# A change to a kernel

A Trainium2 kernel in raw Bass. Each change is traced through the code before it is run; then its result is given, and at the end why.

## The inputs

From the reference program:

~~~python
kernel_name = 'mk_gnn_ffn_d2_gnn_r32_cc86c4'
~~~

The reference program's inputs, by name, type and shape:

~~~text
x: float32 [256, 512]
src: int32 [4352]
dst: int32 [4352]
edge_attr_512: float32 [4352, 512]
L0_gnn_W: float32 [512, 512]
L0_gnn_b: float32 [512]
L0_gnn_diffusion_weights: float32 [4]
L0_ffn_Wr: float32 [512, 4]
L0_ffn_br: float32 [4]
L0_ffn_Wgate: float32 [4, 512, 4]
L0_ffn_bgate: float32 [4, 4]
L0_ffn_W1: float32 [16, 512, 64]
L0_ffn_W3: float32 [16, 512, 64]
L0_ffn_W2: float32 [16, 64, 512]
L1_gnn_path_coeffs: float32 [64]
L1_gnn_path_indices: int32 [64, 3]
L1_ffn_controller: float32 [512, 16, 4]
L1_ffn_f1: float32 [512, 16, 4, 32]
L1_ffn_f2: float32 [16, 4, 32, 512]
~~~

## The kernel

This version passes the check below. Parts that the changes do not touch are left out, as marked.

~~~python
import concourse.bass as bass
from concourse import mybir
from contextlib import ExitStack
def graph_and_experts(nc, x, src, dst, edge, gnn_w, gnn_b, diff_w, wr, br, wgate, bgate,
                      w1, w3, w2, coef, paths, ctrl, f1, f2, out):
    F32, BF16, I32 = mybir.dt.float32, mybir.dt.bfloat16, mybir.dt.int32
    ALU, ACT, AX = mybir.AluOpType, mybir.ActivationFunctionType, mybir.AxisListType
    P = 128
    N, D = x.shape
    H = N // P
    KC = D // P
    E = src.shape[0]
    T = E // P
    NP = coef.shape[0]
    U = 32
    NS = D // U
    G = wr.shape[1]
    EX = wgate.shape[1]
    HC = w2.shape[0] // P
    STEPS = diff_w.shape[0] - 1
    TG = 16
    NG = N // TG
    ES = ctrl.shape[1]
    FC = f2.shape[0] // P
    EQ = ES // FC
    FE = P // EQ
    PH = P // TG
    ROWQ = 4
    RQ = P // ROWQ
    EQX = EX // ROWQ
    QF = FC // EQ
    GR = 32 // TG
    NR = P // 32
    BLOCKS = [10, 14, 10]
    FIRST = [0, 10, 24]
    KEPT = [8, 6, 4]
    PT = 4
    PE_TILES = BLOCKS[0]
    PT2 = [k - PT for k in KEPT]
    ROW_PATHS = -(-NP // 3)
    COL_PATHS = -(-NP // 6)
    assert NS ** 6 <= 2 ** 24
    LEAD, REST_LEAD = 6, 11
    NB = len(BLOCKS)
    QT = -(-PE_TILES // 4)
    BMAX = max(BLOCKS)
    LATE = FIRST[2]
    SLOTS = 12
    OWN_SLOTS, XN_SLOTS, PART_SLOTS = 5, 2, 3
    DR = 5
    BEHIND = 14
    DIRECT = [16, 16, 0]
    SPLIT = 5
    OH_A, OH_B = 5, 9
    assert sum(BLOCKS) == T and STEPS == 3
    with ExitStack() as ctx:
        def sb(name, shape, dt=F32):
            return ctx.enter_context(nc.sbuf_tensor(name, shape, dt))
        def sem(name):
            return ctx.enter_context(nc.semaphore(name))
        psum = ctx.enter_context(nc.psum_tensor("psum", [P, 8 * 512], F32))
        bank = [psum[:, i * 512:(i + 1) * 512] for i in range(8)]
        def path_sums(k):
            return psum[:, 4 * 512:].rearrange("p (s e) -> p s e", e=PT * U)[:, bass.ds(k, 1), :].rearrange("p o e -> p (o e)")
        def more_sums(b, k):
            n = PT2[b] * U
            return psum[:, 0:NS * n].rearrange("p (s e) -> p s e", e=n)[:, bass.ds(k, 1), :].rearrange("p o e -> p (o e)")
        xs = sb("xs", [P, H, D])
        xn = sb("xn", [P, H, D])
        edges = sb("edges", [P, T, D])
        src_t = sb("src_t", [P, H, PE_TILES * P], BF16)
        xn_rows = nc.dram_tensor("xn_rows", [N, D], F32, kind="Internal").ap()
        big = sb("big", [P, (2 * BLOCKS[0] + BLOCKS[1] + BLOCKS[1] - KEPT[1]) * D + T * N // 2 + 2 * T + 3 * NP])
        prod = sb("prod", [P, OWN_SLOTS, BMAX, U])
        dst_oh = sb("dst_oh", [P, DR, N])
        xparts = sb("xparts", [P, 3, H, D], BF16)
        ident = sb("ident", [P, P])
        iota_b = sb("iota_b", [P, N], BF16)
        node_id = sb("node_id", [P, H])
        zero_b = sb("zero_b", [P, P], BF16)
        coef_b = sb("coef_b", [P, NP])
        path_w = sb("path_w", [1, ROW_PATHS + 2 * COL_PATHS], I32)
        idx_f = sb("idx_f", [P, 2, T])
        stats = sb("stats", [P, H, 6])
        mv = sb("mv", [P, H, 2])
        rstd = sb("rstd", [P, H])
        root = sb("root", [P, H + 1])
        eps = sb("eps", [P, 1])
        small = prod[:].rearrange("p s t u -> p (s t u)")
        def extra_slots(room, n):
            return room[:, 0:n * BMAX * U].rearrange("p (s t u) -> p s t u", s=n, u=U)
        slots = [prod[:, i] for i in range(OWN_SLOTS)]
        for room, n in ((xn[:].rearrange("p h d -> p (h d)"), XN_SLOTS),
                        (xparts[:].rearrange("p k h d -> p (k h d)").bitcast(F32), PART_SLOTS),
                        (src_t[:].rearrange("p h n -> p (h n)").bitcast(F32), SLOTS - OWN_SLOTS - XN_SLOTS - PART_SLOTS)):
            slots += [extra_slots(room, n)[:, i] for i in range(n)]
        def slot(n):
            return slots[n % SLOTS]
        def direct(b, p):
            return p < DIRECT[b]
        def carve(base, dt_size=4):
            at = [0]
            flat = base
            def take(shape, dt=F32):
                n = 1
                for s in shape:
                    n *= s
                words = n if dt != BF16 else (n + 1) // 2
                v = flat[:, at[0]:at[0] + words]
                at[0] += words
                assert at[0] <= flat.shape[1], (at[0], flat.shape)
                if dt != F32:
                    v = v.bitcast(dt)
                names = "abcd"[:len(shape)]
                if len(shape) > 1:
                    v = v.rearrange(f"p ({' '.join(names)}) -> p {' '.join(names)}",
                                    **{c: s for c, s in zip(names, shape)})
                return v
            return take
        take = carve(big[:, :])
        w_sb = take([KC, D])
        w1_sb = take([KC, w1.shape[1]])
        w3_sb = take([KC, w3.shape[1]])
        w2_sb = take([HC, D])
        src_oh = take([T, N], BF16)
        take = carve(big[:, :])
        x1g = [take([BLOCKS[0], D]), take([BLOCKS[1], D])]
        late_sums = take([BLOCKS[1] - KEPT[1], D])
        sum_room = [take([BLOCKS[0], D]), late_sums]
        dst_ohb = take([T, N], BF16)
        idx_i = take([2, T], I32)
        path_i = take([NP, 3], I32)[0:1]
        kept_sums = [sum_room[0][:, 0:KEPT[0], :], x1g[1][:, 0:KEPT[1], :], sum_room[0][:, 0:KEPT[2], :]]
        rest_sums = [sum_room[0][:, KEPT[0]:, :], sum_room[1], sum_room[0][:, KEPT[2]:, :]]
        take = carve(x1g[1][:, KEPT[1]:, :].rearrange("p t f -> p (t f)"))
        sum_parts = take([SPLIT, 3, D], BF16)
        late = edges[:, LATE:T, :].rearrange("p t f -> p (t f)")
        take = carve(late)
        xnT = take([KC, N])
        bias_b = take([D])
        eye = take([H, N])
        adj = take([H, N])
        cur = take([H, D])
        cmat = take([H, N])
        link_b = take([H, N], BF16)
        rsum = take([H, 1])
        rinv = take([H, 1])
        w0sum = take([H, 1])
        series, series2 = (xparts[:, k].rearrange("p h d -> p (h d)").bitcast(F32).rearrange("p (h n) -> p h n", h=H)
                           for k in range(2))
        src_bc = carve(small)([PE_TILES * P], BF16)
        rest = carve(small)([H, D])
        take = carve(late)
        take([KC, N])
        hT = take([HC, N])
        gate = [take([N]), take([N])]
        twT = take([N])
        spread = take([HC * P])[:, 0:EQX * (HC * P // EX)].rearrange("p (e n) -> p e n", e=EQX)
        src_b = take([T], BF16)
        ident_b = take([P], BF16)
        dw_b = take([STEPS + 1])
        route_bias = take([G + EX])
        tw_sb = take([H * EX])
        w_cat = take([KC, G + EX])
        take = carve(edges[:, 0:LATE, :].rearrange("p t f -> p (t f)"))
        f1_sb = take([KC, f1.shape[1]])
        f2_lo = take([6, D])
        ctrl_sb = take([KC, ES])
        f2_hi = carve(late)([FC - 6, D])
        take = carve(big[:, :])
        set_of, row_sets, row_group = take([EQ]), take([P // EQ]), take([PH])
        group_of, pair_of = take([PH]), take([GR])
# ... lines 173 to 185 left out
        def load_words(engine, lo, n):
            regs = [engine.alloc_register(f"{engine.engine.name}_word{load_words.made + i}") for i in range(n)]
            load_words.made += n
            engine.load(regs, path_w[0:1, lo:lo + n])
            return [engine.snap(r, donate=True, min_val=0, max_val=NS ** 6 - 1) for r in regs]
        load_words.made = 0
        def moved(engine, value, top):
            reg = engine.alloc_register(f"{engine.engine.name}_moved{load_words.made}")
            load_words.made += 1
            engine.reg_mov(reg, value)
            return engine.snap(reg, donate=True, min_val=0, max_val=top)
        def move_word(engine, words, i):
            words[i] = moved(engine, words[i], NS ** 6 - 1)
        def column(word, field):
            v = word
            if field:
                v = v // NS ** field
            if field < 5:
                v = v % NS
            return nc.s_assert_within(v, 0, NS - 1,
                                      skip_runtime_bounds_check_because="segment numbers are below the segments")
        def segment(ap, seg):
            return ap.rearrange("p t (s u) -> p t s u", u=U)[:, :, bass.ds(seg, 1), :].rearrange("p t o u -> p t (o u)")
        def first_column(words, p):
            return column(words[p % ROW_PATHS], 2 * (p // ROW_PATHS))
        def out_column(words, p):
            return column(words[p % ROW_PATHS], 2 * (p // ROW_PATHS) + 1)
        def single_column(words, p):
            return column(words[p // 6], p % 6)
        def scatter_order(b):
            tiles = [FIRST[b] + i % BLOCKS[b] for i in range(KEPT[b], KEPT[b] + BLOCKS[b])]
            return [(FIRST[b] + i, t) for i, t in enumerate(tiles)]
        def tile_sums(b, t):
            i = t - FIRST[b]
            return kept_sums[b][:, i, :] if i < KEPT[b] else rest_sums[b][:, i - KEPT[b], :]
        def scatter_paths(b):
            n = BLOCKS[b - 1] if b else 0
            return [1 + i * (NP - 4) // n for i in range(n)]
        scatter_tile = {n: t for b in range(NB) for n, t in scatter_order(b)}
        split_tiles = [t for _, t in scatter_order(NB - 1)][BLOCKS[NB - 1] - SPLIT:]
        def gather_bank(t):
            return bank[(0, 1, 2, 4, 5, 6, 7, 3)[t % 8]]
        def copied_before(t):
            return (t + 1) // 2
        def sum_banks(b):
            return [4, 5, 6, 7] + list(range(PT2[b]))
        def banks_before(b):
            return sum(len(sum_banks(i)) for i in range(b))
        def rows_bank(q, h):
            return bank[(6, 7, 0, 1, 2, 3, 4, 5)[H * q + h]]
        def f2_sb(c):
            return f2_lo[:, c, :] if c < 6 else f2_hi[:, c - 6, :]
# ... lines 238 to 244 left out
        chain = sem("chain")
        var_ready, root_ready = sem("var_ready"), sem("root_ready")
        xn_ready, xnT_ps, xnT_ready = sem("xn_ready"), sem("xnT_ps"), sem("xnT_ready")
# ... lines 248 to 262 left out
        block_ps, block_out = sem("block_ps"), sem("block_out")
        scattered, x3_ready = sem("scattered"), sem("x3_ready")
        half_done = sem("half_done")
# ... lines 266 to 276 left out
        def halves(ap):
            return ap.rearrange("(h p) f -> p h f", p=P)
        def rows(ap):
            return ap.rearrange("(c p) n -> p c n", p=P)
        edge_v = edge.rearrange("(p t) f -> p t f", p=P)
        @block.sync
        def _(sp):
            sp.dma_start(idx_i[:, 0], src.rearrange("(p t) -> p t", p=P)).then_inc(idx_in, 16)
            sp.dma_start(idx_i[:, 1], dst.rearrange("(p t) -> p t", p=P)).then_inc(idx_in, 16)
            sp.dma_start(xs[:], halves(x)).then_inc(x_in, 16)
            sp.dma_start(w_sb, rows(gnn_w)).then_inc(w_in, 16)
            sp.dma_start(bias_b, gnn_b.rearrange("(o n) -> o n", o=1).broadcast_to([P, D])).then_inc(bias_in, 16)
# ... lines 289 to 298 left out
            for b in range(NB - 1):
                t = FIRST[b]
                sp.dma_start(edges[:, t:t + BLOCKS[b], :], edge_v[:, t:t + BLOCKS[b], :]).then_inc(edge_in[b], 16)
            for h in range(H):
                sp.wait_ge(xn_ready, 2 * H + h + 1)
                sp.dma_start(xn_rows[h * P:(h + 1) * P, :], xn[:, h, :]).then_inc(xn_out, 16)
            for i, t in enumerate(range(LATE, T, 2)):
                sp.wait_ge(mults, 20 + 8 * i)
# ... lines 307 to 319 left out
            for h in range(H):
                sp.wait_ge(fin, h + 1)
                sp.dma_start(halves(out)[:, h, :], xs[:, h, :]).then_inc(stored, 16)
            sp.wait_ge(stored, 16 * H)
        @block.gpsimd
        def _(pool):
            def eye_of(ap, base, made_at):
                pool.wait_ge(made, made_at)
                return nc.gpsimd.affine_select(out=ap, in_=ap, compare_op=ALU.not_equal, fill=1.0, base=base,
                                               pattern=[[-1, ap.shape[-1]]], channel_multiplier=1)
            nc.gpsimd.memset(ident[:], 0.0).then_inc(made, 1)
            nc.gpsimd.memset(ident_b, 0.0).then_inc(made, 1)
            nc.gpsimd.memset(eye, 0.0).then_inc(made, 1)
            nc.gpsimd.memset(zero_b[:], 0.0).then_inc(const, 1)
            nc.gpsimd.iota(iota_b[:], pattern=[[1, N]], base=0, channel_multiplier=0,
                           allow_small_or_imprecise_dtypes=True).then_inc(const, 1)
            nc.gpsimd.iota(node_id[:], pattern=[[P, H]], base=0, channel_multiplier=1,
                           allow_small_or_imprecise_dtypes=True).then_inc(const, 1)
            nc.gpsimd.memset(eps[:], 1e-5).then_inc(const, 1)
            eye_of(ident[:], 0, 1).then_inc(const, 1)
            eye_of(ident_b, 0, 2).then_inc(const, 1)
            for h in range(H):
                eye_of(eye[:, h, :], P * h, 3).then_inc(const, 1)
            pool.wait_ge(xn_ready, 2 * H)
            nc.gpsimd.memset(spread, 0.0).then_inc(made, 1)
            for j in range(ROWQ):
# ... lines 346 to 349 left out
            def gather_rows(b):
                if b == 1:
                    pool.wait_ge(xn_out, 16 * H)
                else:
                    pool.wait_ge(mults, NP * (b - 1))
                for i in range(BLOCKS[b]):
                    nc.gpsimd.indirect_dma_start(
                        out=x1g[b % 2][:, i, :], out_offset=None, in_=xn_rows,
                        in_offset=bass.IndirectOffsetOnAxis(ap=idx_i[:, 0, FIRST[b] + i:FIRST[b] + i + 1], axis=0))\
                        .then_inc(row_in[b], 16)
# ... lines 360 to 366 left out
            nc.gpsimd.iota(tie.rearrange("p (g t) -> p g t", t=TG), pattern=[[0, PH], [1, TG]], base=0,
                           channel_multiplier=0, allow_small_or_imprecise_dtypes=True).then_inc(sel_ready, 1)
            se_v = select.rearrange("k (c g e) -> k c g e", g=PH, e=EQ)
            for h in range(H):
# ... lines 371 to 375 left out
        def _(act):
            def root_of_variance(n, h):
                act.wait_ge(var_ready, H * n + h + 1)
                nc.scalar.activation(root[:, h:h + 1], mv[:, h, 1:2], ACT.Sqrt, bias=eps[:]).then_inc(root_ready, 1)
            def copy_xnT(stage, to):
                act.wait_ge(xnT_ps, 2 * stage + 1)
                nc.scalar.activation(to[:, 0:2, :].rearrange("p c n -> p (c n)"), bank[0], ACT.Copy)\
                    .then_inc(xnT_ready, 1)
            act.wait_ge(const, 4)
            def copy_broadcast(lo, hi):
                for q in range(lo, hi):
                    n = min(4, PE_TILES - 4 * q) * P
                    act.wait_ge(bc_ps, q + 1)
                    nc.scalar.activation(src_bc[:, q * 512:q * 512 + n], bank[6 + q % 2][:, 0:n], ACT.Copy)\
                        .then_inc(bc_copied, 1)
# ... lines 391 to 395 left out
            act.wait_ge(xnT_ps, 2)
            nc.scalar.activation(xnT[:, 2:4, :].rearrange("p c n -> p (c n)"), bank[1], ACT.Copy).then_inc(xnT_ready, 1)
            act.wait_ge(xnT_ready, 2)
            for h in range(H):
                act.wait_ge(diff_ps, h + 1)
                nc.scalar.activation(xn[:, h, :], bank[6 + h], ACT.Relu, scale=rinv[:, h, :]).then_inc(relu_done, 1)
            for h in range(H):
                root_of_variance(1, h)
# ... lines 404 to 412 left out
            for h in range(H):
                root_of_variance(2, h)
                act.wait_ge(xn_ready, 2 * H + h + 1)
                nc.scalar.activation(xparts[:, 0, h, :], xn[:, h, :], ACT.Copy).then_inc(part_a, 1)
                act.wait_ge(part_r, 2 * h + 1)
                nc.scalar.activation(xparts[:, 1, h, :], rest[:, h, :], ACT.Copy).then_inc(part_a, 1)
            def copy_gathered(t):
                act.wait_ge(gat_ps, t + 1)
                nc.scalar.activation(x1g[0][:, t, :], gather_bank(t), ACT.Copy).then_inc(gathered, 1)
            def one_hot(n):
                if n >= DR:
                    act.wait_ge(scattered, n - DR + 1)
                nc.scalar.activation(dst_oh[:, n % DR, :], dst_ohb[:, scatter_tile[n], :], ACT.Copy).then_inc(dst_made, 1)
            def scattered_at(n):
                b = max(i for i in range(NB) if FIRST[i] <= n)
                return NP * (b + 1) + scatter_paths(b + 1)[n - FIRST[b]]
            words = []
            def scale(n):
# ... lines 431 to 434 left out
                if p == DIRECT[b]:
                    act.wait_ge(edge_in[b], 16 if b < NB - 1 else 16 * (BLOCKS[b] // 2))
                if b and (p % 6 == 0 or p == DIRECT[b]):
                    move_word(act, words, p // 6)
                act.wait_ge(psums, n + 1 - SLOTS)
                act.wait_ge(sums, n + 1 - SLOTS)
                nc.scalar.activation(slot(n)[:, 0:BLOCKS[b], :],
                                     segment(edges[:, FIRST[b]:FIRST[b] + BLOCKS[b], :], single_column(words, p)),
                                     ACT.Copy, scale=coef_b[:, p:p + 1]).then_inc(scaled, 1)
            def copy_sums(b, lo, hi):
                if b >= 2:
                    act.wait_ge(scattered, FIRST[b - 1])
                for i, q in enumerate(sum_banks(b)[lo:hi], lo):
                    act.wait_ge(block_ps, banks_before(b) + i + 1)
                    if i < PT:
                        nc.scalar.activation(
                            kept_sums[b][:, 0:PT, i * P:(i + 1) * P].rearrange("p t (k u) -> p k t u", u=U),
                            bank[q].rearrange("p (k t u) -> p k t u", t=PT, u=U), ACT.Copy).then_inc(block_out, 1)
                    else:
                        w = D // PT2[b]
                        nc.scalar.activation(
                            kept_sums[b][:, PT:KEPT[b], (i - PT) * w:(i - PT + 1) * w].rearrange("p t (k u) -> p k t u", u=U),
                            bank[q].rearrange("p (k t u) -> p k t u", t=PT2[b], u=U), ACT.Copy).then_inc(block_out, 1)
            act.wait_ge(small_in, 16 * 5)
            act.wait_ge(onehot, 2 * T)
            for n in range(DR):
                one_hot(n)
            for t in range(0, BLOCKS[0], 2):
                copy_gathered(t)
            for n in range(NP * NB):
                b, p = n // NP, n % NP
                if b == 1 and p == 0:
                    copy_sums(0, 0, 8)
                if b == 2 and p == 0:
                    act.wait_ge(scattered, FIRST[1])
                    for i in range(BLOCKS[b] - KEPT[b]):
                        nc.scalar.activation(rest_sums[b][:, i, :], zero_b[:, 0:1].broadcast_to([P, D]), ACT.Copy)\
                            .then_inc(cleared[b], 1)
                for m in range(DR, T - SPLIT):
                    if scattered_at(m - DR) + BEHIND == n:
                        one_hot(m)
                if not direct(b, p):
                    scale(n)
                if b == 2 and p == LEAD - 1:
                    copy_sums(1, 0, PT)
                if b == 2 and p == REST_LEAD - 1:
                    copy_sums(1, PT, 8)
            for m in range(DR, T - SPLIT):
                if scattered_at(m - DR) + BEHIND >= NP * NB:
                    one_hot(m)
            copy_sums(NB - 1, 0, 8)
            act.wait_ge(sums, NP * NB)
            act.wait_ge(block_out, banks_before(NB))
            for i in range(SPLIT + 1):
                if i < SPLIT:
                    nc.scalar.activation(sum_parts[:, i, 0, :], tile_sums(NB - 1, split_tiles[i]), ACT.Copy).then_inc(hi_done, 1)
                if i:
                    act.wait_ge(left_done, i)
                    nc.scalar.activation(sum_parts[:, i - 1, 1, :], tile_sums(NB - 1, split_tiles[i - 1]), ACT.Copy)\
                        .then_inc(mid_done, 1)
            for h in range(H):
                root_of_variance(3, h)
            copy_xnT(2, xnT2)
            for i in range(0, H * NR, 2):
                act.wait_ge(y_ps, i + 1)
                nc.scalar.activation(yT[:, :, :, 8 * i:8 * i + 8].rearrange("p k c n -> p (k c) n"),
                                     bank[i].rearrange("p (a n) -> p a n", n=GR * EQ), ACT.Copy).then_inc(y_even, 1)
            for k in range(2):
                act.wait_ge(hidT_ps, k + 1)
                nc.scalar.activation(hid_bd[:, 8 * k:8 * k + 8, :].rearrange("p c n -> p (c n)"), bank[4 + k], ACT.Copy)\
                    .then_inc(bd_made, 1)
            for q in range(QF):
                act.wait_ge(rows_ps, H * q + 1)
                nc.scalar.activation(made_rows[:, q, 0, :], rows_bank(q, 0), ACT.Copy).then_inc(rows_h0, 1)
        @block.vector
        def _(dve):
            links = [0]
            lns = [0]
            def link(ins):
                links[0] += 1
                ins.then_inc(chain, 1)
                dve.wait_ge(chain, links[0])
            def variance(h):
                link(nc.vector.bn_stats(out=stats[:, h, :], in_=xs[:, h, :]))
                nc.vector.bn_aggr(out=mv[:, h, :], in_=stats[:, h, :]).then_inc(var_ready, 1)
            def normalise(h):
                lns[0] += 1
                dve.wait_ge(root_ready, lns[0])
                link(nc.vector.reciprocal(rstd[:, h:h + 1], root[:, h:h + 1]))
                nc.vector.tensor_scalar(xn[:, h, :], xs[:, h, :], mv[:, h, 0:1], rstd[:, h:h + 1],
                                        ALU.subtract, ALU.mult).then_inc(xn_ready, 1)
            def copy_xnT(stage, to):
                dve.wait_ge(xnT_ps, 2 * stage + 2)
                nc.vector.tensor_copy(to[:, 2:4, :].rearrange("p c n -> p (c n)"), bank[1]).then_inc(xnT_ready, 1)
            def one_hots(lo, hi):
                for t in range(lo, hi):
                    nc.vector.tensor_scalar(src_oh[:, t, :], iota_b[:], idx_f[:, 0, t:t + 1], None, ALU.is_equal)\
                        .then_inc(onehot, 1)
                    nc.vector.tensor_scalar(dst_ohb[:, t, :], iota_b[:], idx_f[:, 1, t:t + 1], None, ALU.is_equal)\
                        .then_inc(onehot, 1)
            dve.wait_ge(idx_in, 32)
            nc.vector.tensor_copy(idx_f[:], idx_i).then_inc(idx_ready, 1)
            nc.vector.tensor_copy(src_b, idx_i[:, 0]).then_inc(idx_ready, 1)
            dve.wait_ge(idx_ready, 2)
            dve.wait_ge(const, 3)
            one_hots(0, OH_A)
            dve.wait_ge(x_in, 16)
            for h in range(H):
                variance(h)
            one_hots(OH_A, OH_B)
            for h in range(H):
                normalise(h)
            one_hots(OH_B, T)
            dve.wait_ge(onehot, 2 * T)
            for h in range(H):
                dve.wait_ge(cnt_ps, 1)
                nc.vector.tensor_scalar(link_b[:, h, :], bank[4 + h][:, 0:N], 0.5, None, ALU.is_gt).then_inc(link_ready, 1)
            def src_one_hots(lo, hi):
                for q in range(lo, hi):
                    n = min(4, PE_TILES - 4 * q) * P
                    dve.wait_ge(bc_copied, q + 1)
                    for h in range(H):
                        nc.vector.tensor_scalar(src_t[:, h, q * 512:q * 512 + n], src_bc[:, q * 512:q * 512 + n],
                                                node_id[:, h:h + 1], None, ALU.is_equal).then_inc(src_made, 1)
# ... lines 559 to 561 left out
            for h in range(H):
                last = nc.vector.scalar_tensor_tensor(out=adj[:, h, :], in0=bank[0][:, h * N:(h + 1) * N], scalar=0.5,
                                                      in1=eye[:, h, :], op0=ALU.is_gt, op1=ALU.add,
                                                      accum_out=rsum[:, h, :])
                last.then_inc(adj_ready, 1)
# ... lines 567 to 572 left out
            dve.wait_ge(h_ps, 1)
            nc.vector.tensor_tensor(cur[:, 0, :], bank[2], bias_b, ALU.add).then_inc(h_ready, 1)
            src_one_hots(1, 2)
            dve.wait_ge(s2_ps, 1)
            for h in range(H):
                nc.vector.scalar_tensor_tensor(out=series2[:, h, :], in0=bank[1][:, h * N:(h + 1) * N], scalar=dw_b[:, 3:4],
                                               in1=series2[:, h, :], op0=ALU.mult, op1=ALU.add).then_inc(series2_ready, 1)
            nc.vector.tensor_scalar(series, adj, dw_b[:, 1:2], None, ALU.mult).then_inc(chain, 1)
            nc.vector.tensor_scalar(w0sum, rsum, dw_b[:, 0:1], None, ALU.mult).then_inc(chain, 1)
# ... lines 582 to 586 left out
            dve.wait_ge(h_ps, 2)
            nc.vector.tensor_tensor(cur[:, 1, :], bank[3], bias_b, ALU.add).then_inc(h_ready, 1)
            src_one_hots(2, 3)
            dve.wait_ge(s3_ps, 1)
# ... lines 591 to 601 left out
            R = H * (1 + G)
            sm = [0]
            def room(n):
                v = small[:, sm[0]:sm[0] + n]
                sm[0] += n
                return v
# ... lines 608 to 620 left out
            def pairs():
                return room(R * G * G).rearrange("p (r i j) -> p r i j", i=G, j=G)
# ... lines 623 to 659 left out
                def part(lo, n):
                    return path_w[:, lo:lo + n].rearrange("o (n k) -> o n k", k=1)
# ... lines 662 to 679 left out
            def hidden(c):
                dve.wait_ge(gated, c + 1)
                nc.vector.tensor_tensor(hT[:, c, :], gate[c % 2], bank[2 + c % 4][:, N:2 * N], ALU.mult).then_inc(hid, 1)
# ... lines 683 to 695 left out
            for h in range(H):
                dve.wait_ge(down_ps, h + 1)
                nc.vector.tensor_tensor(xs[:, h, :], xs[:, h, :], bank[2 + h], ALU.add).then_inc(x2_ready, 1)
                dve.wait_ge(x2_ready, h + 1)
                variance(h)
                normalise(h)
                for k in range(2):
                    dve.wait_ge(part_a, 2 * h + k + 1)
                    dve.wait_ge(xn_ready, 2 * H + h + 1)
                    if k:
                        dve.wait_ge(part_r, 2 * h + 1)
# ... lines 707 to 711 left out
            for t in range(1, BLOCKS[0], 2):
                dve.wait_ge(gat_ps, t + 1)
                nc.vector.tensor_copy(x1g[0][:, t, :], gather_bank(t)).then_inc(gathered_odd, 1)
            dve.wait_ge(gathered_odd, BLOCKS[0] // 2)
            words += [[None] * len(words[0]) for _ in range(1, NB)]
            def multiply(n):
# ... lines 718 to 732 left out
                if direct(b, p):
# ... lines 734 to 736 left out
                    nc.vector.scalar_tensor_tensor(
                        out=v, in0=segment(xg[:, 0:tiles, :], first_column(words[b], p)), scalar=coef_b[:, p:p + 1],
                        in1=segment(edges[:, FIRST[b]:FIRST[b] + tiles, :], i2), op0=ALU.mult, op1=ALU.mult).then_inc(mults, 1)
                    return
                dve.wait_ge(scaled, sum(not direct(*divmod(m, NP)) for m in range(n + 1)))
                nc.vector.tensor_tensor(v, segment(xg[:, 0:tiles, :], first_column(words[b], p)), v, ALU.mult).then_inc(mults, 1)
            def add(n):
                b, p = divmod(n, NP)
                if p == 0:
                    dve.wait_ge(mults, n + 1)
                    dve.wait_ge(cleared[b], 1 if b < NB - 1 else BLOCKS[b] - KEPT[b])
                if n:
                    dve.wait_ge(sums, n)
                v = segment(rest_sums[b], out_column(words[b], p))
                nc.vector.tensor_tensor(v, v, slot(n)[:, KEPT[b]:BLOCKS[b], :], ALU.add).then_inc(sums, 1)
            multiply(0)
            for n in range(NP * NB):
                if n + 1 < NP * NB:
                    multiply(n + 1)
                add(n)
            for i in range(SPLIT + 1):
                if i < SPLIT:
                    v = tile_sums(NB - 1, split_tiles[i])
                    dve.wait_ge(hi_done, i + 1)
                    nc.vector.tensor_tensor(v, v, sum_parts[:, i, 0, :], ALU.subtract).then_inc(left_done, 1)
                if i:
                    dve.wait_ge(mid_done, i)
                    nc.vector.tensor_tensor(sum_parts[:, i - 1, 2, :], tile_sums(NB - 1, split_tiles[i - 1]),
                                            sum_parts[:, i - 1, 1, :], ALU.subtract).then_inc(lo_done, 1)
            dve.wait_ge(mults, NP * NB)
            def fold(to, of, k):
                return nc.vector.tensor_reduce(to.rearrange("p (e o) -> p e o", o=1), of.rearrange("p (a e) -> p e a", e=k), AX.X,
                                               ALU.add)
            def count_runs(to, of, k):
                return nc.vector.tensor_reduce(to.rearrange("p (e o) -> p e o", o=1), of.rearrange("p (e a) -> p e a", e=k), AX.X,
                                               ALU.add)
            link(fold(set_of, ident[:], EQ))
            link(count_runs(row_sets, ident[:], P // EQ))
            link(fold(row_group, row_sets, PH))
            link(count_runs(group_of, ident[:], PH))
            fold(pair_of, group_of, GR).then_inc(row_masks, 1)
            nc.vector.tensor_copy(set_wide.rearrange("p (e f) -> p e f", f=FE),
                                  set_of.rearrange("p (e o) -> p e o", o=1).broadcast_to([P, EQ, FE])).then_inc(row_masks, 1)
            nc.vector.tensor_copy(group_wide.rearrange("p (g t) -> p g t", t=TG),
                                  row_group.rearrange("p (g o) -> p g o", o=1).broadcast_to([P, PH, TG])).then_inc(row_masks, 1)
            for h in range(H):
                dve.wait_ge(half_done, h + 1)
                nc.vector.tensor_tensor(xs[:, h, :], xs[:, h, :], bank[2 + h], ALU.add).then_inc(x3_ready, 1)
                if h:
                    normalise(h - 1)
                dve.wait_ge(x3_ready, h + 1)
                variance(h)
            normalise(H - 1)
            copy_xnT(2, xnT2)
            dve.wait_ge(sel_ready, 3)
            dve.wait_ge(lg_ps, 1)
            link(nc.vector.scalar_tensor_tensor(out=logit, in0=tie, scalar=1e-6 / (TG - 1), in1=bank[4][:, 0:P],
                                                op0=ALU.mult, op1=ALU.add))
            lg = logit.rearrange("p (g t) -> p g t", t=TG)
            tp = top.rearrange("p (g o) -> p g o", o=1)
            link(nc.vector.tensor_reduce(tp, lg, AX.X, ALU.max))
            nc.vector.tensor_tensor(permT.rearrange("p (g t) -> p g t", t=TG), lg, tp.broadcast_to([P, PH, TG]), ALU.is_equal)\
                .then_inc(perm_ready, 1)
            dve.wait_ge(perm_ready, 1)
            nc.vector.tensor_copy(permT_b, permT).then_inc(perm_ready, 1)
            dve.wait_ge(row_masks, 3)
            dve.wait_ge(pt_ps, 1)
            for k in range(GR):
                nc.vector.tensor_scalar(perm_r[:, :, :, k, :].rearrange("p h c e -> p (h c) e"),
                                        bank[5][:, 0:P].rearrange("p (c e) -> p c e", e=EQ), pair_of[:, k:k + 1], None, ALU.mult)\
                    .then_inc(bd_ready, 1)
            for i in range(1, H * NR, 2):
                dve.wait_ge(y_ps, i + 1)
                nc.vector.tensor_copy(yT[:, :, :, 8 * i:8 * i + 8].rearrange("p k c n -> p (k c) n"),
                                      bank[i].rearrange("p (a n) -> p a n", n=GR * EQ)).then_inc(y_odd, 1)
            for h in range(H):
                dve.wait_ge(pf_ps, h + 1)
                nc.vector.tensor_tensor(
                    back[:, h], bank[h].rearrange("p (a n) -> p a n", n=P),
                    group_wide.rearrange("p (a n) -> p a n", a=1).broadcast_to([P, QF, P]), ALU.mult).then_inc(back_ready, 1)
# ... lines 817 to 825 left out
            for h in range(H):
                dve.wait_ge(res_ps, h + 1)
                nc.vector.tensor_tensor(xs[:, h, :], xs[:, h, :], bank[6 + h], ALU.add).then_inc(fin, 1)
        @block.tensor
        def _(pe):
            mm = nc.tensor.matmul
            def keep_warm(to, n):
                for _ in range(n):
                    mm(to[:, 0:N], zero_b[:], iota_b[:], start=True, stop=True)
            def transpose_xn(stage):
                for h in range(H):
                    if stage:
                        keep_warm(bank[5], ((34, 6), (18, 12))[stage - 1][h])
                    pe.wait_ge(xn_ready, H * (stage if stage < 2 else 3) + h + 1)
                    for kc in range(KC):
                        last = nc.tensor.transpose(bank[kc // 2][:, (kc % 2) * N + h * P:(kc % 2) * N + (h + 1) * P],
# ... lines 842 to 849 left out
            def broadcast(q):
                if q >= 2:
                    pe.wait_ge(bc_copied, q - 1)
                for t in range(4 * q, min(4 * q + 4, PE_TILES)):
                    last = mm(bank[6 + q % 2][:, (t % 4) * P:(t % 4 + 1) * P], src_b[:, t:t + 1].broadcast_to([P, P]),
                              ident_b, start=True, stop=True)
                last.then_inc(bc_ps, 1)
            def count(lo, hi):
                for t in range(lo, hi):
                    pe.wait_ge(onehot, 2 * (t + 1))
                    for h in range(H):
                        last = mm(bank[4 + h][:, 0:N], src_oh[:, t, h * P:(h + 1) * P], dst_ohb[:, t, :],
                                  start=t == 0, stop=t == T - 1)
                if hi == T:
                    last.then_inc(cnt_ps, 1)
# ... lines 865 to 871 left out
            def project(h, lo, hi):
                for kc in range(lo, hi):
                    last = mm(bank[2 + h], xnT[:, kc, h * P:(h + 1) * P], w_sb[:, kc, :], start=kc == 0, stop=kc == KC - 1)
                if hi == KC:
                    last.then_inc(h_ps, 1)
            def square(to, left, right, done, ready):
                for h in range(H):
                    for c in range(H):
                        pe.wait_ge(ready, c + 1)
                        last = mm(to[:, h * N:(h + 1) * N], left[:, c, h * P:(h + 1) * P], right[:, c, :],
                                  start=c == 0, stop=c == H - 1)
                last.then_inc(done, 1)
# ... lines 884 to 913 left out
            for c in range(HC):
                if c >= 4:
                    pe.wait_ge(hid, c - 3)
                for n, w in enumerate((w1_sb, w3_sb)):
                    for kc in range(KC):
                        last = mm(bank[2 + c % 4][:, n * N:(n + 1) * N], w[:, kc, c * P:(c + 1) * P], xnT[:, kc, :],
                                  start=kc == 0, stop=kc == KC - 1)
                last.then_inc(up_ps, 1)
                if c == 4:
                    pe.wait_ge(tw_ready, H)
                    for h in range(H):
                        last = nc.tensor.transpose(bank[7][0:EX, h * P:(h + 1) * P], tw_sb[:, h * EX:(h + 1) * EX], ident[:])
                    last.then_inc(twT_ps, 1)
                if c == 5:
                    pe.wait_ge(twT_ready, ROWQ)
                    pe.wait_ge(sel_ready, 1)
                    for i in range(HC // ROWQ):
                        for j in range(ROWQ):
                            last = mm(bank[(0, 1, 6, 7)[j]][:, i * N:(i + 1) * N],
                                      spread[j * RQ:j * RQ + EX, 2 * i:2 * i + 2, :].rearrange("k e n -> k (e n)"),
                                      twT[j * RQ:j * RQ + EX, :], start=True, stop=True)
                            if i == HC // ROWQ - 1:
                                last.then_inc(tw_ps, 1)
            pe.wait_ge(w2_in, 16)
            for h in range(H):
                for c in range(HC):
                    if h == 0 and c % 2 == 0:
                        pe.wait_ge(hid_w, c // 2 + 1)
                    last = mm(bank[2 + h], hT[:, c, h * P:(h + 1) * P], w2_sb[:, c, :], start=c == 0, stop=c == HC - 1)
                last.then_inc(down_ps, 1)
            def gather_part(t, h, k):
                last = mm(gather_bank(t), src_t[:, h, t * P:(t + 1) * P], xparts[:, k, h, :],
                          start=h == 0 and k == 0, stop=h == H - 1 and k == 2)
                if h == H - 1 and k == 2:
                    last.then_inc(gat_ps, 1)
            def gather(t):
                if t % 2 == 0:
                    pe.wait_ge(gathered, copied_before(t - 7))
                else:
                    pe.wait_ge(gathered_odd, (t - 7) // 2)
                for h in range(H):
                    for k in range(3):
                        gather_part(t, h, k)
            def scatter(b, n, t):
                if n == FIRST[b]:
                    pe.wait_ge(sums, NP * (b + 1))
                if t == FIRST[b] or n == 0:
                    pe.wait_ge(block_out, banks_before(b + 1))
                pe.wait_ge(dst_made, n + 1)
                for h in range(H):
                    last = mm(bank[2 + h], dst_oh[:, n % DR, h * P:(h + 1) * P], tile_sums(b, t), start=n == 0, stop=False)
                last.then_inc(scattered, 1)
            def scatter_split(i):
                pe.wait_ge(lo_done, i + 1)
                for h in range(H):
                    for k in range(3):
                        last = mm(bank[2 + h], dst_ohb[:, split_tiles[i], h * P:(h + 1) * P], sum_parts[:, i, k, :],
                                  start=False, stop=i == SPLIT - 1 and k == 2)
                    if i == SPLIT - 1:
                        last.then_inc(half_done, 1)
            pe.wait_ge(src_made, 2 * QT)
            pe.wait_ge(part_a, 2)
            pe.wait_ge(part_r, 2)
            pe.wait_ge(x2_ready, 1)
            for t in range(8):
                if t == 7:
                    pe.wait_ge(x2_ready, H)
                for k in range(3):
                    gather_part(t, 0, k)
            for k in range(3):
                pe.wait_ge((part_a, part_a, part_r)[k], (3, 4, 4)[k])
                for t in range(8):
                    gather_part(t, 1, k)
            for t in range(8, BLOCKS[0]):
                gather(t)
            pe.wait_ge(packed, 3)
            words = load_words(pe, ROW_PATHS + COL_PATHS, COL_PATHS)
            for b in range(NB):
                scatters = scatter_order(b - 1) if b else []
                scatter_at = scatter_paths(b)
                if b == 0:
                    pe.wait_ge(gathered, copied_before(BLOCKS[0]))
                    pe.wait_ge(gathered_odd, BLOCKS[0] // 2)
                for i, q in enumerate(sum_banks(b)):
                    if b:
                        pe.wait_ge(block_out, banks_before(b - 1) + i + 1)
                    mm(bank[q], zero_b[:], dst_ohb[:, 0:2, :].rearrange("p t n -> p (t n)"), start=True, stop=False)
                    for _ in range(2 if b else 0):
                        mm(bank[4][:, 0:N], zero_b[:], iota_b[:], start=False, stop=False, skip_group_check=True)
                for p in range(NP):
                    if b and p % 6 == 0:
# ... lines 1005 to 1007 left out
                    product = slot(NP * b + p)
                    last = mm(path_sums(to), ident[:], product[:, 0:PT].rearrange("p t u -> p (t u)"),
                              start=False, stop=False, skip_group_check=True)
                    if KEPT[b] > PT:
                        last = mm(more_sums(b, to), ident[:], product[:, PT:KEPT[b]].rearrange("p t u -> p (t u)"),
                                  start=False, stop=False, skip_group_check=True)
                    last.then_inc(psums, 1)
                    if KEPT[b] > PT and b and p % 2:
                        mm(bank[4][:, 0:N], zero_b[:], iota_b[:], start=False, stop=False, skip_group_check=True)
                    if p in scatter_at:
                        scatter(b - 1, *scatters[scatter_at.index(p)])
                for q in sum_banks(b):
                    mm(bank[q], zero_b[:], dst_ohb[:, 0:2, :].rearrange("p t n -> p (t n)"), start=False, stop=True).then_inc(block_ps, 1)
            pe.wait_ge(sums, NP * NB)
            for n, t in scatter_order(NB - 1)[:BLOCKS[NB - 1] - SPLIT]:
                scatter(NB - 1, n, t)
            for i in range(SPLIT):
                scatter_split(i)
            transpose_xn(2)
            pe.wait_ge(ctrl_in, 16)
            for kc in range(KC):
                for h in range(H):
                    last = mm(bank[4][h * ES:(h + 1) * ES, 0:P], ctrl_sb[:, kc, :], xnT2[:, kc, h * P:(h + 1) * P],
                              start=kc == 0, stop=kc == KC - 1)
            last.then_inc(lg_ps, 1)
            keep_warm(bank[7], 14)
            pe.wait_ge(perm_ready, 1)
            nc.tensor.transpose(bank[5][:, 0:P], permT, ident[:]).then_inc(pt_ps, 1)
            keep_warm(bank[7], 5)
            pe.wait_ge(bd_ready, GR)
            for h in range(H):
                for kc in range(KC):
                    for r in range(NR):
                        last = mm(bank[NR * h + r][:, kc * P:(kc + 1) * P], xn[32 * r:32 * r + 32, h, kc * P:(kc + 1) * P],
                                  perm_r[32 * r:32 * r + 32, h].rearrange("p c g e -> p (c g e)"), start=True, stop=True)
                        if kc == KC - 1:
                            last.then_inc(y_ps, 1)
            pe.wait_ge(y_even, 1)
            pe.wait_ge(y_odd, 1)
            pe.wait_ge(perm_ready, 2)
            for q in range(QF):
                for h in range(H):
                    last = mm(bank[h][:, q * P:(q + 1) * P], select[h * ES:(h + 1) * ES, q * P:(q + 1) * P],
                              permT_b[h * ES:(h + 1) * ES, :], start=True, stop=True)
                    if q == QF - 1:
                        last.then_inc(pf_ps, 1)
            pe.wait_ge(y_even, 2)
            keep_warm(bank[2], 10)
            pe.wait_ge(y_even, H * NR // 2)
            pe.wait_ge(y_odd, H * NR // 2)
            pe.wait_ge(f1_in, 16 * 2 * KC)
            for k in range(2):
                for i in range(EQ):
                    for kc in range(KC):
                        for j in range(2):
                            c = 8 * k + 2 * i + j
                            last = mm(bank[2 + k][64 * j:64 * j + 64, i * P:(i + 1) * P], yT[:, kc, c, :],
                                      f1_sb[:, kc, c * P:(c + 1) * P], start=kc == 0, stop=kc == KC - 1)
                last.then_inc(in_ps, 1)
            for k in range(2):
# ... lines 1068 to 1070 left out
                for i in range(EQ):
                    last = nc.tensor.transpose(bank[4 + k][:, i * P:(i + 1) * P], hid_x[:, k, i, :], ident[:])
                last.then_inc(hidT_ps, 1)
            keep_warm(bank[6], 2)
# ... lines 1075 to 1090 left out
def kernel(**inputs):
# ... lines 1092 to 1095 left out
    E, D, HID = a["L0_ffn_W1"].shape
# ... lines 1097 to 1107 left out
    args = [nc.dram_tensor(f"in_{k}", v.shape, mybir.dt.from_np(v.dtype), kind="ExternalInput").ap()
            for k, v in arrays.items()]
    out = nc.dram_tensor("out", a["x"].shape, mybir.dt.float32, kind="ExternalOutput").ap()
# ... lines 1111 to 1114 left out
~~~

## The check

Each version is built for the chip and then run in the instruction-level simulator with its race detector on. The run must end, and the outputs must be finite and agree with the reference within bounds. A version can fail by a data race, a semaphore race, a deadlock, NaN or inf, wrong values, a read of memory that it has not written, or a refusal by the build. The simulator fills memory that was never written with NaN and refuses most reads of bytes that still belong to an earlier tile. The race detector takes semaphore waits and drains, with what follows from them, as order. Queue order serves between TensorE's matmuls and transposes, except in the row-tile case below; on another engine it does not order a compute instruction's write after an earlier compute instruction's read, whatever the distance. It also counts as data races, when nothing orders them, two engines on one PSUM bank and 32-partition quadrant, reads included; two matmuls from different row tiles of one tiling mode into one bank and quadrant; and two Pool instructions in which different Q7 cores both read or both write the same 16 partitions, the cores being counted from each operand's start partition. A wait on an engine's compute instruction covers its earlier compute instructions. Most reads of SBUF or PSUM bytes last written under another tensor's name are refused, padding included.

## Change 1, to the kernel above

~~~diff
--- before.py
+++ after.py
@@ -50,7 +50,8 @@
     DR = 5
     BEHIND = 14
     DIRECT = [16, 16, 0]
-    SPLIT = 5
+    SPLIT = 9
+    KEPT_AT = BLOCKS[2] - KEPT[2] - (BLOCKS[2] - SPLIT)
     OH_A, OH_B = 5, 9
     assert sum(BLOCKS) == T and STEPS == 3
     with ExitStack() as ctx:
@@ -132,7 +133,7 @@
         path_i = take([NP, 3], I32)[0:1]
         kept_sums = [sum_room[0][:, 0:KEPT[0], :], x1g[1][:, 0:KEPT[1], :], sum_room[0][:, 0:KEPT[2], :]]
         rest_sums = [sum_room[0][:, KEPT[0]:, :], sum_room[1], sum_room[0][:, KEPT[2]:, :]]
-        take = carve(x1g[1][:, KEPT[1]:, :].rearrange("p t f -> p (t f)"))
+        take = carve(x1g[1].rearrange("p t f -> p (t f)"))
         sum_parts = take([SPLIT, 3, D], BF16)
         late = edges[:, LATE:T, :].rearrange("p t f -> p (t f)")
         take = carve(late)
@@ -482,19 +483,27 @@
             for m in range(DR, T - SPLIT):
                 if scattered_at(m - DR) + BEHIND >= NP * NB:
                     one_hot(m)
-            copy_sums(NB - 1, 0, 8)
             act.wait_ge(sums, NP * NB)
-            act.wait_ge(block_out, banks_before(NB))
+            act.wait_ge(scattered, FIRST[2])
             for i in range(SPLIT + 1):
+                if i == 2:
+                    copy_sums(NB - 1, 0, 8)
+                if i == KEPT_AT:
+                    act.wait_ge(block_out, banks_before(NB))
                 if i < SPLIT:
                     nc.scalar.activation(sum_parts[:, i, 0, :], tile_sums(NB - 1, split_tiles[i]), ACT.Copy).then_inc(hi_done, 1)
                 if i:
                     act.wait_ge(left_done, i)
                     nc.scalar.activation(sum_parts[:, i - 1, 1, :], tile_sums(NB - 1, split_tiles[i - 1]), ACT.Copy)\
                         .then_inc(mid_done, 1)
-            for h in range(H):
-                root_of_variance(3, h)
+            def keep_x3(h):
+                act.wait_ge(xn_ready, 3 * H + h + 1)
+                nc.scalar.activation(xs[:, h, :], bank[2 + h], ACT.Copy).then_inc(x3_ready, 1)
+            root_of_variance(3, 0)
+            keep_x3(0)
+            root_of_variance(3, 1)
             copy_xnT(2, xnT2)
+            keep_x3(1)
             for i in range(0, H * NR, 2):
                 act.wait_ge(y_ps, i + 1)
                 nc.scalar.activation(yT[:, :, :, 8 * i:8 * i + 8].rearrange("p k c n -> p (k c) n"),
@@ -514,14 +523,14 @@
                 links[0] += 1
                 ins.then_inc(chain, 1)
                 dve.wait_ge(chain, links[0])
-            def variance(h):
-                link(nc.vector.bn_stats(out=stats[:, h, :], in_=xs[:, h, :]))
+            def variance(h, of=xs[:]):
+                link(nc.vector.bn_stats(out=stats[:, h, :], in_=of[:, h, :]))
                 nc.vector.bn_aggr(out=mv[:, h, :], in_=stats[:, h, :]).then_inc(var_ready, 1)
-            def normalise(h):
+            def normalise(h, of=xs[:]):
                 lns[0] += 1
                 dve.wait_ge(root_ready, lns[0])
                 link(nc.vector.reciprocal(rstd[:, h:h + 1], root[:, h:h + 1]))
-                nc.vector.tensor_scalar(xn[:, h, :], xs[:, h, :], mv[:, h, 0:1], rstd[:, h:h + 1],
+                nc.vector.tensor_scalar(xn[:, h, :], of[:, h, :], mv[:, h, 0:1], rstd[:, h:h + 1],
                                         ALU.subtract, ALU.mult).then_inc(xn_ready, 1)
             def copy_xnT(stage, to):
                 dve.wait_ge(xnT_ps, 2 * stage + 2)
@@ -779,14 +788,11 @@
                                   set_of.rearrange("p (e o) -> p e o", o=1).broadcast_to([P, EQ, FE])).then_inc(row_masks, 1)
             nc.vector.tensor_copy(group_wide.rearrange("p (g t) -> p g t", t=TG),
                                   row_group.rearrange("p (g o) -> p g o", o=1).broadcast_to([P, PH, TG])).then_inc(row_masks, 1)
+            x3 = psum[:, 2 * 512:4 * 512].rearrange("p (h d) -> p h d", h=H)
             for h in range(H):
                 dve.wait_ge(half_done, h + 1)
-                nc.vector.tensor_tensor(xs[:, h, :], xs[:, h, :], bank[2 + h], ALU.add).then_inc(x3_ready, 1)
-                if h:
-                    normalise(h - 1)
-                dve.wait_ge(x3_ready, h + 1)
-                variance(h)
-            normalise(H - 1)
+                variance(h, x3)
+                normalise(h, x3)
             copy_xnT(2, xnT2)
             dve.wait_ge(sel_ready, 3)
             dve.wait_ge(lg_ps, 1)
@@ -959,9 +965,12 @@
                     pe.wait_ge(sums, NP * (b + 1))
                 if t == FIRST[b] or n == 0:
                     pe.wait_ge(block_out, banks_before(b + 1))
+                if n == 0:
+                    for h in range(H):
+                        mm(bank[2 + h], ident[:], xs[:, h, :], start=True, stop=False)
                 pe.wait_ge(dst_made, n + 1)
                 for h in range(H):
-                    last = mm(bank[2 + h], dst_oh[:, n % DR, h * P:(h + 1) * P], tile_sums(b, t), start=n == 0, stop=False)
+                    last = mm(bank[2 + h], dst_oh[:, n % DR, h * P:(h + 1) * P], tile_sums(b, t), start=False, stop=False)
                 last.then_inc(scattered, 1)
             def scatter_split(i):
                 pe.wait_ge(lo_done, i + 1)
@@ -1035,6 +1044,7 @@
             nc.tensor.transpose(bank[5][:, 0:P], permT, ident[:]).then_inc(pt_ps, 1)
             keep_warm(bank[7], 5)
             pe.wait_ge(bd_ready, GR)
+            pe.wait_ge(x3_ready, H)
             for h in range(H):
                 for kc in range(KC):
                     for r in range(NR):
~~~

### Trace

1. The diff, hunk by hunk.
- `SPLIT` goes from 5 to 9. `KEPT_AT = 10 - 4 - (10 - 9) = 5`.
- `sum_parts` is carved from the start of `x1g[1]`, shape [9, 3, D] bf16.
- ACT tail: waits `sums` and `scattered >= 10`. `copy_sums(2, 0, 8)` moves to i == 2 and the `block_out` wait to i == 5. New `keep_x3(h)` copies `bank[2 + h]` into `xs` and raises `x3_ready`.
- `variance` and `normalise` take a source `of`.
- DVE tail: the add into `xs` is removed. Both functions read `x3`, banks 2 and 3.
- PE `scatter`: at n == 0 identity matmuls seed banks 2 and 3 with `xs` (`start=True`). The scatters use `start=False`.
- PE waits `x3_ready >= H` before the `y_ps` matmuls.

2. Sizes. A bank is 512 fp32 and receives `xs[:, h, :]`, so D = 512, KC = 4, NS = 16. `dst_ohb[:, 0:2, :]` fills a bank, so N = 256 and H = 2. T = 34. PT2 = [4, 2, 0]. `sum_banks` has 8, 6 and 4 entries, so `banks_before` = 0, 8, 14, 18.

3. Space. `sum_parts` needs 9·3·512/2 = 6912 words, and `x1g[1]` holds 14·512 = 7168. The carve assert holds. All views belong to `big`, so no tensor name changes.

4. Does `sum_parts` overwrite live data? It now covers `kept_sums[1] = x1g[1][:, 0:6]`.
- `scatter_order(1)` gives tiles 16..23 at n = 10..17, then tiles 10..15 at n = 18..23. The last six are read from `kept_sums[1]` by PE during block 2's path loop.
- Those reads are complete only at `scattered >= 24`. The new wait is `act.wait_ge(scattered, FIRST[2])`, and `FIRST = [0, 10, 24]`, so `FIRST[2]` = 24. Step 1's value 10 was wrong: it is 24.
- This wait precedes the first hi write, so ACT's writes follow all PE reads of `kept_sums[1]`.
- DVE's multiplies read `x1g[1]` in block 1. `sums >= NP * NB` is a later DVE instruction and covers them.
- ACT's own earlier writes there, `copy_sums(1, ...)`, lie behind PE's `block_out >= 14` wait in `scatter` at t == 10 (n = 18), and so behind `scattered`.
- DVE's lo writes follow `mid_done`, which inherits the same order.

5. Split tiles. `scatter_order(2)` is i = 4..13, giving tiles 28..33 and then 24..27. `[1:]` gives 29..33, 24..27.
- i = 0..4 are rest tiles (`sum_room[0][:, 5:10]`), written by DVE's `add` and covered by `sums >= NP * NB`.
- i = 5..8 are kept tiles 24..27, written by `copy_sums(2)` on ACT. `act.wait_ge(block_out, 18)` stands at i == 5, before the hi read of tile 24.
- `copy_sums(2)` at i == 2 waits `scattered >= 10` and `block_ps` 15..18. PE raises those after the path loop with no dependence on `hi_done`.
- It writes tiles 0..3 of `sum_room[0]`, disjoint from the rest tiles that DVE changes in place.

6. Tail on PE. One plain scatter remains: n = 24, t = 28.
- `n == FIRST[2]` waits `sums`. `t == 24` is false, so there is no `block_out` wait. Tile 28 is a rest tile and needs none.
- `dst_made >= 25`: ACT makes `one_hot` 0..4, then `range(5, 25)`, which totals 25. `one_hot(24)` waits `scattered >= 20`, reached in block 2.
- This scatter writes banks 2 and 3 while ACT may read banks 4..7, which are different banks.
- `scatter_split(i)` waits `lo_done >= i + 1`. The chain hi(i), left(i), mid(i), lo(i) keeps its form. At i = 9 ACT waits `left_done >= 9` and DVE waits `mid_done >= 9`; both totals are 9.
- `transpose_xn(2)` warms bank 5 and later `lg_ps` writes bank 4. Both follow `lo_done >= 9`, which follows ACT's `block_out >= 18` wait, so the copies out of banks 4..7 are complete.

7. The seed at n == 0, in block 1's path loop.
- Banks 2 and 3 are sum banks of block 0 only (`more_sums(0)` covers banks 0..3). The seed follows `block_out >= 8`, so ACT's reads are complete.
- Block 1 uses banks 0, 1 and 4..7. `more_sums(1)` spans 16·64 = 1024 words, banks 0 and 1. No other `start=True` reaches banks 2 or 3 until `half_done`.
- The Trainium skill's page "PSUM — Partial Sum Buffer" names an identity matmul with `first_mm` as the way to seed a group. It writes all 512 columns and 128 partitions, so every later `start=False` matmul adds.
- Operands `ident[:]` and `xs` are both fp32 in SBUF, with 512 output columns.
- `xs` was last written by DVE's `x2_ready` add, and PE waited `x2_ready >= H` at t == 7.
- The next write of `xs`, `keep_x3`, follows `half_done` through `xn_ready`, so it comes after the seed's read.

8. DVE on `x3`.
- h = 0: `half_done >= 1` fires on the last matmul into bank 2. PE then writes only bank 3 while DVE reads bank 2. h = 1 waits `half_done >= 2`.
- `bn_stats` and `tensor_scalar` each take one PSUM tensor input. The pointer scalars are in SBUF.
- `var_ready`: three earlier rounds give 6, so this round gives 7 and 8. `root_of_variance(3, h)` waits `6 + h + 1`. `lns` reaches 7 and 8, matching `root_ready`.
- `mv` is written by `bn_aggr` and read after `root_ready`, which follows `var_ready`.
- `xn` holds product slots. Their readers are PE (covered by `half_done`) and DVE's multiplies and adds (covered through the `hi_done` waits).

9. ACT `keep_x3` against DVE in PSUM. The same page counts two readers of one bank as a collision.
- `keep_x3(0)` waits `xn_ready >= 7`, DVE's last read of bank 2. DVE then reads bank 3.
- `keep_x3(1)` waits `xn_ready >= 8`, the last read of bank 3. DVE's `copy_xnT` reads bank 1 and ACT's reads bank 0.
- `xs` readers before this write: DVE's earlier instructions, such as the stage-2 variance and normalise, covered by ACT's wait on the later `xn_ready` increments, and PE's seed (step 7).

10. Is there a cycle?
- ACT: root(0) needs variance(0). `keep_x3(0)` needs normalise(0), which needs root(0). root(1) needs variance(1).
- `copy_xnT(2)` needs `xnT_ps >= 5`, which needs `xn_ready` 7 and 8. normalise(1) needs root(1), issued earlier on ACT.
- The tail of `transpose_xn` is left out. Its printed part writes banks 0, 1 and 5.
- PE's `x3_ready >= 2` needs `keep_x3(1)`, which depends on nothing later than `xnT_ps`. All waits can be met.

11. Removed block. The waits `x3_ready >= h + 1` on DVE went with the add.
- The `y_ps` matmuls write banks 0..7, including 2 and 3. The new PE wait orders them after ACT's copies.
- The final `xs + bank[6 + h]` on DVE waits `res_ps`, a later PE increment, so it follows `keep_x3`.
- `x3_ready` has one incrementing engine and totals 2.

12. Weighing. No printed access is unordered, the counts agree and the values match: x3 = xs + scattered sums, with each split tile carried in three bf16 parts. The riskiest new access is ACT's write of `sum_parts` over `kept_sums[1]`, closed by `act.wait_ge(scattered, FIRST[2])`. The next is the overwrite of banks 2 and 3, closed by `pe.wait_ge(x3_ready, H)`. The version is expected to pass.

Verdict before the run: it passes the check (chance of passing: 80 in 100).

### Result

The version passed the check. It also gave the right result on a Trainium2 chip.

## Why change 1 passed

A near version failed with a data race:

~~~text
PsumBankConflict: PSUM bank conflict (core 0): Activation READ(psum) and the earlier DVE READ(psum) both use PSUM bank 2, partitions 0-31, and nothing orders them: the earlier instruction is DVE instruction #616 and engine Activation is only synchronized with DVE instructions through #608.
Prior Instruction I-8314 : DVE BNStats wait:S[half_done]>=1 out=[dt.float32@stats_set:[[12, 128], [1, 6]]] in=[dt.float32@psum_set+1024:[[4096, 128], [1, 512]]]  update:S[chain]++1
[cut]
~~~

From that version to this one:

~~~diff
--- before.py
+++ after.py
@@ -497,9 +497,12 @@
                     nc.scalar.activation(sum_parts[:, i - 1, 1, :], tile_sums(NB - 1, split_tiles[i - 1]), ACT.Copy)\
                         .then_inc(mid_done, 1)
-            for h in range(H):
-                act.wait_ge(half_done, h + 1)
+            def keep_x3(h):
+                act.wait_ge(xn_ready, 3 * H + h + 1)
                 nc.scalar.activation(xs[:, h, :], bank[2 + h], ACT.Copy).then_inc(x3_ready, 1)
-                root_of_variance(3, h)
+            root_of_variance(3, 0)
+            keep_x3(0)
+            root_of_variance(3, 1)
             copy_xnT(2, xnT2)
+            keep_x3(1)
             for i in range(0, H * NR, 2):
                 act.wait_ge(y_ps, i + 1)
~~~

The change leaves the third residual sum in PSUM banks 2 and 3, read by two engines: DVE through `variance(h, x3)` and `normalise(h, x3)`, ACT through the copy into `xs`. The Trainium skill's page "PSUM — Partial Sum Buffer" states that two engines on one bank and quadrant collide, reads against reads included; the message applies the same rule.

The line that holds it is `act.wait_ge(xn_ready, 3 * H + h + 1)` in `keep_x3`. With H = 2 the values are 7 and 8, raised by the `tensor_scalar` in `normalise`, DVE's last read of the sum in `bank[2 + h]`.

The near version waited `act.wait_ge(half_done, h + 1)`. That orders ACT's copy after PE's last write only. DVE leaves `dve.wait_ge(half_done, h + 1)` on the same increment, so both start on bank 2 with nothing between them. The message names the DVE side, I-8314, `BNStats wait:S[half_done]>=1`, and says ACT is synchronized with DVE only through #608 while the read is #616. The ACT instruction is cut off; it is likely the copy of `bank[2 + h]` at h = 0.

The new wait needs `root_of_variance(3, h)` ahead of `keep_x3(h)`, since `normalise` waits `root_ready`; the old order with the new wait would deadlock (not run). The kernel before the change had no ACT read of that sum.

The trace in hindsight. Step 9 decided it: the `xn_ready` waits 7 and 8 keep ACT off banks 2 and 3 until DVE has finished. Step 12 ranked two other accesses above this one.

Step 1, "`scattered >= 10`": `FIRST[2]` is 24, corrected in step 4. Step 8, "PE then writes only bank 3", leaves out the `keep_warm(bank[5], ...)` matmuls of `transpose_xn(2)`, issued before its wait on `xn_ready`; they touch neither bank 2 nor bank 3, so the step's conclusion stands.

Step 7, "The next write of `xs`, `keep_x3`" holds, as do the counts 6912 of 7168, 18, 25 and 9.

Steps resting on left-out lines include step 10 on the tail of `transpose_xn`, step 11 on where `res_ps` is raised, step 4 on `multiply`'s `xg`, step 8 on the second of the three earlier `var_ready` rounds. The pass settles these for the check; the chip run gave the right result.

To carry over. When a value stays in a PSUM bank and both ACT and DVE read it, check that one reader waits on the other's last read of that bank; a wait by both on PE's completion semaphore orders each after the write but not against each other.
